# A change to a kernel

A Trainium2 kernel in raw Bass. Each change is traced through the code before it is run; then its result is given, and at the end why.

## The inputs

From the reference program:

~~~python
kernel_name = 'mk_seq_preln_d2_jaxref_r8_146b26'
~~~

The reference program's inputs, by name, type and shape:

~~~text
L0_attn_x: float32 [1, 2048, 128]
L0_attn_w_qkv: float32 [384, 128]
L0_attn_b_qkv: float32 [384]
L0_attn_w_proj: float32 [128, 128]
L0_attn_b_proj: float32 [128]
L0_ffn_w_gate: float32 [352, 128]
L0_ffn_w_up: float32 [352, 128]
L0_ffn_w_down: float32 [128, 352]
L1_attn_w_qkv: float32 [128, 3072]
L1_attn_w_out: float32 [1024, 128]
L1_attn_b_out: float32 [128]
L1_attn_logit_scale: float32 [16, 1, 1]
L1_ffn_ln1_w: float32 [128]
L1_ffn_ln2_w: float32 [128]
L1_ffn_Wq: float32 [128, 128]
L1_ffn_Wk: float32 [128, 32]
L1_ffn_Wv: float32 [128, 32]
L1_ffn_Wo: float32 [128, 128]
L1_ffn_Wr: float32 [128, 8]
L1_ffn_Wg: float32 [8, 128, 256]
L1_ffn_Wu: float32 [8, 128, 256]
L1_ffn_Wd: float32 [8, 256, 128]
~~~

## The kernel

This version passes the check below. Parts that the changes do not touch are left out, as marked.

~~~python
import concourse.bass as bass
from concourse import mybir
from contextlib import ExitStack
from functools import partial
import numpy as np
F32 = mybir.dt.float32
F16 = mybir.dt.float16
BF16 = mybir.dt.bfloat16
U32 = mybir.dt.uint32
ALU = mybir.AluOpType
ACT = mybir.ActivationFunctionType
AX = mybir.AxisListType
P = 128
TOK = 2048
NT = TOK // P
CH = 512
NC = TOK // CH
TPC = CH // P
C = 128
NH = 16
HD = 8
GH = 4
NG = NH // GH
Q4 = 32
# ... lines 25 to 31 left out
RING = 4
# ... lines 33 to 44 left out
        block = ctx.enter_context(nc.Block())
# ... lines 46 to 56 left out
def norm_rows(nc, M, ctx, name, src, dst, subtract_mean):
    def sb(n, shape, dt=F32):
        return ctx.enter_context(nc.sbuf_tensor(name + n, shape, dt))
# ... lines 60 to 90 left out
def two_norms_stage(nc, M, name, weight, loads, loaded, clear):
    with ExitStack() as ctx:
        def sb(n, shape, dt=F32):
            return ctx.enter_context(nc.sbuf_tensor(name + n, shape, dt))
        centred, sq = sb("centred", [P, NT, C]), sb("sq", [P, NT, C])
        tot, mean, var, rstd, dev, t1, t2 = (sb(n, [P, NT]) for n in ("tot", "mean", "var", "rstd", "dev", "t1", "t2"))
        step, to_root, rooted, inv_ready, done, turned, cleared = (
            ctx.enter_context(nc.semaphore(name + n)) for n in (
                "step", "to_root", "rooted", "inv_ready", "done", "turned", "cleared"))
        block = ctx.enter_context(nc.Block())
# ... lines 101 to 153 left out
def norm_stage(nc, M, name, src, dst, dstT, subtract_mean=True, weight=None, loads=(), loaded=None,
               clear=()):
    with ExitStack() as ctx:
        vector, scalar, done = norm_rows(nc, M, ctx, name, src, dst, subtract_mean)
        turned = ctx.enter_context(nc.semaphore(name + "turned"))
        cleared = ctx.enter_context(nc.semaphore(name + "cleared"))
        block = ctx.enter_context(nc.Block())
# ... lines 161 to 194 left out
def local_attention(nc, M, args, norm):
    NQ = 3 * Q4
    SC = float(HD) ** -0.5
    with ExitStack() as ctx:
        def sb(n, shape, dt=F32):
            return ctx.enter_context(nc.sbuf_tensor("la_" + n, shape, dt))
        def sem(n):
            return ctx.enter_context(nc.semaphore("la_" + n))
        wq, wk = sb("wq", [P, NG, NQ]), sb("wk", [P, NG, NQ])
        wv = sb("wv", [P, C])
        wo = sb("wo", [P, NG, C])
# ... lines 206 to 211 left out
        top = sb("top", [P, GH * NT])
# ... lines 213 to 219 left out
        on = sb("on", [P, CH])
# ... lines 221 to 226 left out
        psS = [M.ps[:, n, :] for n in range(3)]
        psB, psO, psD = M.ps[0:Q4, 3, :], M.ps[:, 4, :], M.ps[:, 5, :]
# ... lines 229 to 233 left out
        FIT = CH // KW
        TOPS = [(u, min(u + FIT, GH * NT)) for u in range(0, GH * NT, FIT)]
        NTOP = len(TOPS)
        NS = NC * GH
# ... lines 238 to 242 left out
        def wait(eng, sem, count):
            if count > 0:
                eng.wait_ge(sem, count)
# ... lines 246 to 350 left out
        def values(pe, S):
            g, s = divmod(S, NS)
            c, j = divmod(s, GH)
            K = g * NC + c
            pe.wait_ge(probs, S + 1)
            if j == 0:
                pe.wait_ge(probsB, K + 1)
                wait(pe, o_out, K)
            for i in range(TPC):
                t = c * TPC + i
                nc.tensor.matmul(psO[Q4 * j:Q4 * j + Q4, i * P:(i + 1) * P], v[:, g, t, j, :],
                                 pA[:, S % RING, i * P:(i + 1) * P], start=True, stop=False)
                last = nc.tensor.matmul(psO[Q4 * j:Q4 * j + Q4, (i + 1) * P - Q4:(i + 1) * P], v[0:Q4, g, t + 1, j, :],
                                        pB[:, K % 2, (j * TPC + i) * Q4:(j * TPC + i + 1) * Q4], start=False, stop=True)
            last.then_inc(pv, 1)
# ... lines 366 to 404 left out
        STEPS, CHUNKS = NG * NS, NG * NC
# ... lines 406 to 499 left out
def quantize(link, nc, src, dst, scr, n, keep_next=False):
    nb = n // BLK
    u, b, top, inv = (s[:, 0:m] for s, m in zip(scr, (n, n, nb, nb)))
    def blocks(ap):
        return ap.rearrange("p (a i) -> p a i", i=BLK)
    link(nc.vector.tensor_reduce(top, blocks(src), AX.X, ALU.max, apply_absolute_value=True))
# ... lines 506 to 520 left out
def quantized_ffn(nc, M, args, norm):
    WN = 2 * 3 * P + FF
    with ExitStack() as ctx:
        def sb(n, shape, dt=F32):
            return ctx.enter_context(nc.sbuf_tensor("qf_" + n, shape, dt))
        def sem(n):
            return ctx.enter_context(nc.semaphore("qf_" + n))
# ... lines 528 to 542 left out
        block = ctx.enter_context(nc.Block())
        psX, psY = M.ps[:, 0, :], M.ps[:, 3, :]
        FIRST, REST = range(2), range(2, TPC)
        @block.vector
        def _(dve):
# ... lines 548 to 550 left out
            def rows(c):
# ... lines 552 to 570 left out
            def add(c):
# ... lines 572 to 678 left out
DH = 64
NPAIR = NH // 2
LOG_100 = 4.605170185988092
W_UP = 256.0
K_UP, Q_UP = 256.0, 16.0
SAFE = 60.0
def cosine_attention(nc, M, args, norm):
    with ExitStack() as ctx:
        def sb(n, shape, dt=F32):
            return ctx.enter_context(nc.sbuf_tensor("ca_" + n, shape, dt))
        def sem(n):
            return ctx.enter_context(nc.semaphore("ca_" + n))
        W3 = 3 * P
        KT = NT
        NSTEP = NC * KT
        ND = NSTEP // 2
        DPC = KT // 2
        STEPS = NPAIR * NSTEP
        w_hi, w_lo = sb("w_hi", [P, NPAIR * W3], F16), sb("w_lo", [P, NPAIR * W3], F16)
        x_hi, x_lo = sb("x_hi", [P, TOK], F16), sb("x_lo", [P, TOK], F16)
        wo = sb("wo", [P, NPAIR * P])
# ... lines 700 to 719 left out
        prob = sb("prob", [P, RING, 2, CH])
# ... lines 721 to 723 left out
        on = sb("on", [P, CH])
# ... lines 725 to 729 left out
        psS = [M.ps[:, 2 * b:2 * b + 2, :] for b in range(2)]
        psO = [M.ps[:, 4 + 2 * b, :] for b in range(2)]
        psD = M.ps[:, 5, :]
        psP = M.ps[:, 7, :]
        def wait(eng, sem, count):
            if count > 0:
                eng.wait_ge(sem, count)
# ... lines 737 to 748 left out
        def turned_bank(u, alone):
            bank = M.ps[:, 4 + u % 4, :] if alone else psP
            return bank.bitcast(F16).rearrange("p (j n) -> p j n", j=2)
        def make_pe(pe, n, D, alone=False):
            if D in PROJECT:
# ... lines 754 to 763 left out
                bank, ts, ws = projected(t, alone)[:, 0:W3], slice(t * P, (t + 1) * P), slice(n * W3, (n + 1) * W3)
# ... lines 765 to 785 left out
        def make_act(act, n, D, alone=False):
            b = n % 2
            if D in PROJECT:
                t = PROJECT[D][0] * TPC + PROJECT[D][1]
                bank = projected(t, alone)
                act.wait_ge(qkv, n * NT + t + 1)
                wait(act, normed, n * NC)
                nc.scalar.activation(qk[:, t, :, :].rearrange("p a d -> p (a d)"), bank[:, 0:2 * P], ACT.Copy,
                                     scale=1.0 / W_UP).then_inc(qk_in, 1)
# ... lines 795 to 801 left out
            if D in TURNS:
# ... lines 803 to 805 left out
                bank = turned_bank(2 * c + kind, alone)
# ... lines 807 to 810 left out
        def make_dve(dve, n, D, alone=False):
# ... lines 812 to 836 left out
            if D in TURNS:
                c, kind = TURNS[D]
                bank, cs = turned_bank(2 * c + kind, alone), slice(c * CH, (c + 1) * CH)
                dve.wait_ge(t_in, n * NU + 2 * c + kind + 1)
                if kind == 0:
                    nc.vector.tensor_copy(qhh[b][DH:P, :, cs], bank[0:DH, :, :])
                    nc.vector.tensor_copy(qlo[b][0:DH, cs], bank[DH:P, 0, :])
                    nc.vector.tensor_copy(qlo[b][DH:P, cs], bank[DH:P, 1, :]).then_inc(t_moved, 1)
                else:
                    nc.vector.tensor_copy(khi[b][0:DH, cs], bank[0:DH, 0, :])
                    nc.vector.tensor_copy(khi[b][DH:P, cs], bank[0:DH, 1, :]).then_inc(t_moved, 1)
# ... lines 848 to 853 left out
        def make_pool(pool, n, c, alone=False):
            K = n * NC + c
            ts = slice(c * TPC, (c + 1) * TPC)
            if not alone:
                pool.wait_ge(qk_in, n * NT + (c + 1) * TPC)
                wait(pool, summed, K)
                nc.gpsimd.tensor_tensor(sq[:, :, :, :], qk[:, ts, :, :], qk[:, ts, :, :], ALU.mult).then_inc(squared, 1)
            pool.wait_ge(summed, K + 1)
# ... lines 862 to 868 left out
        def where(G):
            n, s = divmod(G, NSTEP)
            c, kt = divmod(s, KT)
            return n, c, kt, n * NC + c
        def score_whole(pe, G):
            n, c, kt, K = where(G)
            b = n % 2
            wait(pe, probs, G - 1)
# ... lines 877 to 882 left out
        def score_rest(pe, G):
            n, c, kt, K = where(G)
            b = n % 2
            for j in range(2):
                rows = slice(j * DH, (j + 1) * DH)
                last = nc.tensor.matmul(psS[G % 2][:, j, :], khi[b][rows, kt * P:(kt + 1) * P], qlo[b][rows, c * CH:(c + 1) * CH],
                                        start=False, stop=True)
            last.then_inc(scores, 1)
        def values(pe, G):
            n, c, kt, K = where(G)
            pe.wait_ge(probs, G + 1)
            if kt == 0:
                wait(pe, y_read, K - 1)
            for j in range(2):
                last = nc.tensor.matmul(psO[c % 2][j * DH:(j + 1) * DH, :], v[n % 2][:, kt, j * DH:(j + 1) * DH],
                                        prob[:, G % RING, j, :], start=(kt == 0), stop=(kt == KT - 1))
            last.then_inc(pv, 1)
# ... lines 900 to 909 left out
        def project(pe, K):
            n = K // NC
            pe.wait_ge(o_out, K + 1)
            pe.wait_ge(rec_in, K + 1)
            for i in range(TPC):
                for j in range(2):
                    rows = slice(j * DH, (j + 1) * DH)
# ... lines 917 to 939 left out
        def exps(act, G):
            act.wait_ge(scores, G + 1)
            wait(act, pv, G - RING + 1)
            wait(act, added, G - RING + 1)
            nc.scalar.activation(prob[:, G % RING, :, :], psS[G % 2], ACT.Exp, bias=shift[:, 0:1],
                                 scale=1.0 / (K_UP * Q_UP)).then_inc(probs, 1)
        def copy_out(act, K):
            act.wait_ge(pv, (K + 1) * KT)
            wait(act, y_full, K)
            nc.scalar.activation(on[:, :], psO[K % 2], ACT.Copy).then_inc(o_out, 1)
# ... lines 950 to 971 left out
        def accumulate(dve, G):
            n, c, kt, K = where(G)
            a = acc[:, K % 2, :, :]
            dve.wait_ge(probs, G + 1)
            if kt == 0:
                wait(dve, den, K - 1)
                nc.vector.tensor_copy(a, prob[:, G % RING, :, :]).then_inc(added, 1)
            else:
                dve.wait_ge(added, G)
                nc.vector.tensor_tensor(a, a, prob[:, G % RING, :, :], ALU.add).then_inc(added, 1)
# ... lines 982 to 995 left out
        def add_pool(pool, K):
            pool.wait_ge(y_read, K + 1)
            xs = M.X[:, K % NC * TPC:(K % NC + 1) * TPC, :]
            nc.gpsimd.tensor_tensor(xs, xs, yw[:, 0, :, :], ALU.add).then_inc(y_half, 1)
            pool.wait_ge(y_half, K + 1)
            nc.gpsimd.tensor_tensor(xs, xs, yw[:, 1, :, :], ALU.add).then_inc(y_added, 1)
        loads = ((w, "ca_w"), (factor[:, :], "ca_ls"), (bo[:, :], "ca_bo"), (wo[:, :], "ca_wo"))
        norm(loads=[(dst, args[src]) for dst, src in loads], loaded=w_in)
        block = ctx.enter_context(nc.Block())
# ... lines 1005 to 1023 left out
        def _(act):
            act.wait_ge(step, 1)
            nc.scalar.activation(factor[:, :], factor[:, :], ACT.Exp).then_inc(step, 1)
            act.wait_ge(w_in, 64)
            for hi, _, src, up in splits:
                nc.scalar.activation(hi, src, ACT.Copy, scale=up).then_inc(hi_in, 1)
# ... lines 1030 to 1050 left out
        def _(dve):
# ... lines 1052 to 1056 left out
            nc.vector.tensor_reduce(most[:, :], factor[:, :], AX.X, ALU.max).then_inc(step, 1)
            dve.wait_ge(step, 3)
            nc.vector.tensor_scalar(shift[:, :], most[:, :], -1.0, SAFE, ALU.mult, ALU.add).then_inc(step, 1)
# ... lines 1060 to 1072 left out
            nc.vector.tensor_tensor(M.X[:, :, :], M.X[:, :, :], bo[:, :].unsqueeze(1).broadcast_to([P, NT, C]),
                                    ALU.add).then_inc(ready, 1)
            for D in range(ND):
                make_dve(dve, 0, D, alone=True)
            attend_dve(dve)
def causal_attention(nc, M, args, norm):
    SC = float(HD) ** -0.5
    SH = 3 * HD
    with ExitStack() as ctx:
        def sb(n, shape, dt=F32):
            return ctx.enter_context(nc.sbuf_tensor("gq_" + n, shape, dt))
# ... lines 1084 to 1089 stand in the diff
        wv = sb("wv", [P, GH * HD])
        wo = sb("wo", [P, C])
# ... lines 1092 to 1101 stand in the diff
        k = sb("k", [P, TOK], F16)
        v = sb("v", [P, NT, GH, Q4])
        qs = sb("qs", [P, AHEAD, CH], F16)
        part = sb("part", [P, 2, GH, TPC, NC])
# ... lines 1106 to 1123 stand in the diff
        psS = [M.ps[:, 2 * b:2 * b + 2, :] for b in range(2)]
        psO = M.ps[:, 4, :]
        ITEMS = [(0, 0), (0, 1), (1, 0), (1, 1)] + [(c, n) for c in (2, 3) for n in range(NG)] + [(1, 2), (1, 3), (0, 2), (0, 3)]
        NI = len(ITEMS)
        LAST_OF = [max(i for i in range(NI) if ITEMS[i][0] == c) for c in range(NC)]
        STEPS, FIRST, WHOLE = [], [], []
        for i, (c, n) in enumerate(ITEMS):
            FIRST.append(len(STEPS))
            STEPS += [(i, kt, jp) for kt in range((c + 1) * TPC) for jp in range(2)]
            WHOLE.append(len(STEPS) // 2)
        NS = len(STEPS)
        def lo_q(c, kt):
            return max(0, kt * P - c * CH)
        def top_width(t, m):
            return min(CH, (t + 1) * P - m * CH)
        TOPS = []
        for i, (c, n) in enumerate(ITEMS):
            units = [("top", i, t, m, j) for t in range(c * TPC, (c + 1) * TPC) for m in range(c + 1) for j in range(GH)]
            picks = [("pick", c, -1)] if n == 0 else []
            turn = [("turn", i - 1)] if i else []
            TOPS += picks + [("pick", c, n)] + units[:TURN_AFTER] + turn + units[TURN_AFTER:]
        TOPS.append(("turn", NI - 1))
        COST = {"pick": 0, "turn": 450, "o": 560, "back": 690, "project": 690}
        EVENTS, UPTO, TURN_OF, LAST_TOP, O_OF, PICK_OF = [], [], [0] * NI, [0] * NI, [0] * NI, {}
        at_d, at_s, x = 0.0, 0.0, 0
        due = []
        def emit(event):
# ... lines 1151 to 1158 left out
            if event[0] == "pick":
                PICK_OF[event[1:]] = u
            return COST[event[0]] if event[0] != "top" else 80 + 1.04 * top_width(event[2], event[3])
        def ahead(until, turned):
            nonlocal at_d, x
            while at_d < until or (turned is not None and ("turn", turned) not in EVENTS):
                if due and due[0][0] <= at_d:
                    at_d += emit(due.pop(0)[1])
                elif x < len(TOPS):
                    at_d += emit(TOPS[x])
# ... lines 1169 to 1180 stand in the diff
                    due.append((at_s + 6500, ("project", ITEMS[i - 1][0])))
        for _, event in due:
            emit(event)
        for event in TOPS[x:]:
            emit(event)
        BODY = len(EVENTS)
        for event in (("o", NI - 1), ("back", ITEMS[-1][0]), ("project", ITEMS[-1][0])):
            emit(event)
# ... lines 1189 to 1192 left out
        def wait(eng, sem, count):
            if count > 0:
                eng.wait_ge(sem, count)
        def project_qk(pe, c):
            wait(pe, raw_in, 2 * c)
            cs = slice(EXT + c * CH, EXT + (c + 1) * CH)
            for m in range(2):
                for a in range(2):
                    last = nc.tensor.matmul(M.ps[:, 2 * m + a, :], wqk[:, m, a, :], M.xT[:, cs], start=True, stop=True)
                last.then_inc(proj, 1)
# ... lines 1203 to 1213 stand in the diff
            nc.vector.tensor_tensor(lo[:, c, :, :], rot[:, c % 2, :, :], hi[:, c, :, :], ALU.subtract).then_inc(lo_in, 1)
# ... lines 1215 to 1233 stand in the diff
            nc.gpsimd.tensor_tensor(lo[:, c, :, :], rot[:, c % 2, :, :], hi[:, c, :, :], ALU.subtract).then_inc(lo_in, 1)
        def bank_of(u):
            return M.ps[:, 5 + u % 3, :]
        def events_pe(pe, a, e):
            for u in range(a, e):
                what, bank = EVENTS[u][0], bank_of(u)
                if u >= 3:
                    if EVENTS[u - 3][0] == "pick":
                        pe.wait_ge(picked, PICKS[u - 2])
                    else:
                        pe.wait_ge(read, READS[u - 2])
                if what == "pick":
                    _, c, n = EVENTS[u]
                    pe.wait_ge(lo_in, c + 1)
                    w, a_, rows = (pick_q, 0, slice(n * Q4, (n + 1) * Q4)) if n >= 0 else (pick_k, 1, slice(0, Q4))
                    nc.tensor.matmul(bank, w[rows, 0, :], hi[rows, c, a_, :], start=True, stop=False)
                    nc.tensor.matmul(bank, w[rows, 1, :], lo[rows, c, a_, :], start=False, stop=True).then_inc(full, 1)
                elif what == "top":
                    _, i, t, m, j = EVENTS[u]
                    c, n = ITEMS[i]
# ... lines 1254 to 1265 stand in the diff
                    for y in range(TPC):
                        last = nc.tensor.transpose(bank.bitcast(F16)[:, y * P:(y + 1) * P],
                                                   mt[:, i % 2, y, :, :].rearrange("p j r -> p (j r)"), M.identH[:, :])
                    last.then_inc(full, 1)
                elif what == "o":
# ... lines 1271 to 1277 stand in the diff
                    pe.wait_ge(read, READS[O_OF[LAST_OF[c]] + 1])
                    for y in range(TPC):
                        last = nc.tensor.transpose(bank[:, y * P:(y + 1) * P],
                                                   heads[:, c, y, :, :, :].rearrange("p n j d -> p (n j d)"), M.identF[:, :])
                    last.then_inc(full, 1)
                else:
                    pe.wait_ge(read, READS[EVENTS.index(("back", EVENTS[u][1])) + 1])
                    for y in range(TPC):
                        last = nc.tensor.matmul(bank[:, y * P:(y + 1) * P], headsT[:, y * P:(y + 1) * P], wo[:, :],
                                                start=True, stop=True)
                    last.then_inc(full, 1)
        def picks_act(act, a, e):
            for u in range(a, e):
# ... lines 1291 to 1294 left out
                act.wait_ge(full, u + 1)
                if n < 0:
                    nc.scalar.activation(k[:, cs], bank_of(u), ACT.Identity, bias=sixteen[:, 0:1]).then_inc(picked, 1)
                else:
                    nc.scalar.activation(qall[:, n, cs], bank_of(u), ACT.Copy).then_inc(picked, 1)
        def events_dve(dve, a, e):
            for u in range(a, e):
                what, bank = EVENTS[u][0], bank_of(u)
                if what == "pick":
                    continue
                dve.wait_ge(full, u + 1)
# ... lines 1306 to 1318 stand in the diff
                    i = EVENTS[u][1]
                    c, n = ITEMS[i]
                    if i >= AHEAD:
                        dve.wait_ge(scores, FIRST[i - AHEAD + 1])
                    nc.vector.tensor_tensor(qs[:, i % AHEAD, :], qall[:, n, c * CH:(c + 1) * CH], bank.bitcast(F16)[:, 0:CH],
                                            ALU.add).then_inc(read, 1)
                elif what == "o":
                    i = EVENTS[u][1]
                    c, n = ITEMS[i]
                    o_rows = bank.rearrange("p (t j r) -> p t j r", t=TPC, r=Q4)
                    if i:
                        dve.wait_ge(read, READS[O_OF[i - 1] + 1])
                    nc.vector.reciprocal(rden[:, :, :], o_rows[:, :, :, HD]).then_inc(inverted, 1)
                    dve.wait_ge(inverted, i + 1)
                    nc.vector.tensor_tensor(heads[:, c, :, n, :, :], o_rows[:, :, :, 0:HD],
                                            rden[:, :, :].unsqueeze(3).broadcast_to([P, TPC, GH, HD]), ALU.mult).then_inc(read, 1)
                elif what == "back":
                    wait(dve, full, u)
                    nc.vector.tensor_copy(headsT[:, :], bank).then_inc(read, 1)
                else:
                    c = EVENTS[u][1]
                    xs = M.xn[:, c * TPC:(c + 1) * TPC, :].rearrange("p t c -> p (t c)")
                    nc.vector.tensor_tensor(xs, xs, bank, ALU.add).then_inc(read, 1)
        def shifts_dve(dve, i):
            b = i % 2
            dve.wait_ge(topped, i + 1)
            if i >= 2:
                dve.wait_ge(full, TURN_OF[i - 2] + 1)
            t_hi, t_lo = (mt[:, b, :, :, SH + r:SH + r + 1].rearrange("p t j r -> p t (j r)") for r in range(2))
            nc.vector.tensor_scalar(t_hi, top16[:, b, :, :], 1.0 / 16, None, ALU.mult).then_inc(mt_first, 1)
# ... lines 1349 to 1354 stand in the diff
            if i >= 2:
                pool.wait_ge(full, TURN_OF[i - 2] + 1)
            t_hi, t_lo = (mt[:, b, :, :, SH + r:SH + r + 1].rearrange("p t j r -> p t (j r)") for r in range(2))
            nc.gpsimd.tensor_tensor(scaled[:, :, :], top16[:, b, :, :], sixteenth[:, :, :], ALU.mult).then_inc(mt_high, 1)
            nc.gpsimd.tensor_tensor(t_hi, top16[:, b, :, :], sixteenth[:, :, :], ALU.mult).then_inc(mt_high, 1)
            pool.wait_ge(mt_high, 2 * (i - BY_DVE + 1))
            nc.gpsimd.tensor_tensor(t_lo, scaled[:, :, :], t_hi, ALU.subtract).then_inc(mt_ready, 1)
        def score(pe, S):
# ... lines 1363 to 1369 stand in the diff
                pe.wait_ge(raw_in, 2 * NC)
            wait(pe, probs, S - 1)
# ... lines 1372 to 1379 stand in the diff
        def values(pe, B):
# ... lines 1381 to 1406 stand in the diff
                pe.wait_ge(w_in, 16 * len(loads))
                project_qk(pe, 0)
                for t in range(NT):
                    last = nc.tensor.matmul(M.ps[:, 4, t * GH * HD:(t + 1) * GH * HD], M.xT[:, EXT + t * P:EXT + (t + 1) * P],
                                            wv[:, :], start=True, stop=True)
                last.then_inc(vproj, 1)
                project_qk(pe, 1)
                events_pe(pe, 0, 6)
                project_qk(pe, 2)
                events_pe(pe, 6, 12)
                project_qk(pe, 3)
                u = 12
                for S in range(NS):
                    upto = max(u, UPTO[S])
                    half = (u + upto) // 2 if S != FIRST[STEPS[S][0]] else upto
                    events_pe(pe, u, half)
# ... lines 1423 to 1432 stand in the diff
                high_act(act, 0)
                act.wait_ge(vproj, 1)
                nc.scalar.activation(v[:, :, :, 0:HD], M.ps[:, 4, :].rearrange("p (t j d) -> p t j d", t=NT, d=HD), ACT.Copy
                                     ).then_inc(v_in, 1)
                raw_act(act, 1)
                picks_act(act, 0, 6)
                raw_act(act, 2)
                picks_act(act, 6, 12)
                raw_act(act, 3)
                high_act(act, 1)
                u = 12
                for S in range(NS):
                    upto = max(u, UPTO[S])
                    picks_act(act, u, upto)
# ... lines 1447 to 1453 stand in the diff
            def _(pool):
                for c in range(1, NC):
                    rotate_pool(pool, c)
                    if c > 1:
# ... lines 1458 to 1465 stand in the diff
                raw_dve(dve, 0)
                low_dve(dve, 0)
                events_dve(dve, 0, NE_)
NE = 8
FE = 256
def mixture(nc, M, args, norm, out):
    with ExitStack() as ctx:
        def sb(n, shape, dt=F32):
            return ctx.enter_context(nc.sbuf_tensor("mx_" + n, shape, dt))
        def sem(n):
            return ctx.enter_context(nc.semaphore("mx_" + n))
# ... lines 1477 to 1492 left out
        (wr_in, wfree, routed, less, exped, step, gu, silu, prod, y_full, y_read, added, gates_ready, clipped, finished, stored, xh_in,
         xl_in, halved, split) = (sem(n) for n in (
# ... lines 1495 to 1500 left out
        block = ctx.enter_context(nc.Block())
        @block.sync
        def _(sp):
# ... lines 1504 to 1512 left out
            rows = out.rearrange("o (t p) c -> p (o t) c", p=P)
            for c in range(NC):
                sp.wait_ge(finished, c + 1)
                sp.dma_start(rows[:, c * TPC:(c + 1) * TPC, :], M.X[:, c * TPC:(c + 1) * TPC, :]).then_inc(stored, 16)
            sp.wait_ge(stored, 16 * NC)
        @block.tensor
        def _(pe):
# ... lines 1520 to 1524 left out
            def unit(i, e, b, u):
                c, f = divmod(u, FT)
                if u == 0:
                    pe.wait_ge(w_in[b], 32 * i + 32)
                    pe.wait_ge(split, e + 1)
# ... lines 1530 to 1556 left out
        def _(act):
# ... lines 1558 to 1561 left out
            nc.scalar.activation(z[1][:, :, :], z[0][:, :, :], ACT.Exp).then_inc(exped, 1)
            with act.Fori(0, NE // 2) as i:
                for b in range(2):
                    e = 2 * i + b
                    for u in range(NU):
                        act.wait_ge(gu, e * NU + u + 1)
                        act.wait_ge(prod, e * NU + u + 2)
                        nc.scalar.activation(act_g[:, u % 2, :], psG[u % 3][0], ACT.Silu, scale=1.0 / W_UP).then_inc(silu, 1)
        @block.gpsimd
        def _(pool):
            with pool.Fori(0, NE // 2) as i:
                for b in range(2):
# ... lines 1574 to 1577 left out
                    nc.gpsimd.tensor_tensor(w_hi[b][:, :], wgu[b][:, :], zero[:, :].broadcast_to([P, 2 * FE]),
                                            ALU.add).then_inc(halved, 1)
                    pool.wait_ge(halved, 4 * i + 2 * b + 2)
                    nc.gpsimd.tensor_tensor(w_lo[b][:, :], wgu[b][:, :], w_hi[b][:, :], ALU.subtract).then_inc(split, 1)
        @block.vector
        def _(dve):
# ... lines 1584 to 1589 left out
            ahead = (prod, prod, prod, y_read, y_read, wfree, wfree, added)
            for i, s in enumerate(ahead):
                V.memset(m[0][:, :], 0.0).then_inc(s, 1)
                dve.wait_ge(s, ahead[:i + 1].count(s))
# ... lines 1594 to 1604 left out
            for best in range(2):
                top, one = m[2 + best], z[2 + best]
# ... lines 1607 to 1650 left out
            for c in range(NC):
# ... lines 1652 to 1654 left out
                V.tensor_tensor(M.X[:, ts, :], M.X[:, ts, :], total[:, ts, :], ALU.add).then_inc(finished, 1)
# ... lines 1656 to 1661 left out
def store_stage(nc, M, out):
    with ExitStack() as ctx:
        stored = ctx.enter_context(nc.semaphore("stored"))
        block = ctx.enter_context(nc.Block())
        o_v = out.rearrange("o (t p) c -> p (o t) c", p=P)
        @block.sync
        def _(sp):
            for c in range(NC):
                sp.dma_start(o_v[:, c * TPC:(c + 1) * TPC, :], M.X[:, c * TPC:(c + 1) * TPC, :]).then_inc(stored, 16)
# ... lines 1671 to 1673 left out
def build(nc, args, out, stages=99):
    with ExitStack() as ctx:
        M = Memory()
        def sb(n, shape, dt=F32):
            return ctx.enter_context(nc.sbuf_tensor(n, shape, dt))
        M.X = sb("x", [P, NT, C])
        M.xn = sb("xn", [P, NT, C])
        M.hn = sb("hn", [P, NT, C])
        M.ln = sb("ln", [P, 2])
        M.den4 = sb("den4", [P, GH])
        M.xT = sb("xT", [P, NTV * P])
        M.identF = sb("identF", [P, P])
        M.identH = sb("identH", [P, P], F16)
        M.heads4 = sb("heads4", [P, GH])
        M.ps = ctx.enter_context(nc.psum_tensor("ps", [P, 8, CH], F32))
# ... lines 1689 to 1702 left out
def constants():
# ... lines 1704 to 1727 left out
            mt[p, t, :, 2 + (t * P + p) // WIN % 8] = BIG
    k["la_mt"] = mt
    k["den4"] = np.zeros((P, GH), np.float32)
    k["den4"][Q4 * np.arange(GH) + HD, np.arange(GH)] = 1.0
    inv = (np.float32(1.0) / np.float32(10000.0) ** (np.arange(0, HD, 2, dtype=np.float32) / np.float32(HD))).astype(np.float32)
    ang = np.arange(TOK, dtype=np.float32)[:, None] * inv
    cos, sin = np.cos(ang).T, np.sin(ang).T
    k["gq_cos"] = np.tile(np.concatenate([cos, cos]), (NH, 1)).astype(np.float32)
# ... lines 1736 to 1742 stand in the diff
    for p in range(P):
        at = p % Q4 // HD * Q4 + p % HD
        pick_q[p, 0, [at, at + 2 * HD]] = 1.0
        pick_q[p, 1, at + HD] = 1.0
        pick_k[p, 0, [at, at + HD]] = 1.0
# ... lines 1748 to 1754 stand in the diff
    a = {"x": x["L0_attn_x"]}
    w = x["L0_attn_w_qkv"].T
    b = x["L0_attn_b_qkv"]
    def thrice(m):
        m = m.reshape(m.shape[:-1] + (NG, 1, Q4))
        return np.ascontiguousarray(np.broadcast_to(m, m.shape[:-2] + (3, Q4))).reshape(m.shape[:-2][:-1] + (NG, 3 * Q4))
    a["la_wq"], a["la_wk"] = thrice(w[:, 0:C]), thrice(w[:, C:2 * C])
    a["la_wv"] = w[:, 2 * C:]
    a["la_bq"], a["la_bk"] = thrice(b[0:C]).T, thrice(b[C:2 * C]).T
# ... lines 1764 to 1766 left out
    def rows(m):
# ... lines 1768 to 1805 left out
~~~

## The check

Each version is built for the chip and then run in the instruction-level simulator with its race detector on. The run must end, and the outputs must be finite and agree with the reference within bounds. A version can fail by a data race, a semaphore race, a deadlock, NaN or inf, wrong values, a read of memory that it has not written, or a refusal by the build. The simulator fills memory that was never written with NaN and refuses most reads of bytes that still belong to an earlier tile.

## Change 1, to the kernel above

~~~diff
--- before.py
+++ after.py
@@ -1084,6 +1084,9 @@
         def sem(n):
             return ctx.enter_context(nc.semaphore("gq_" + n))
         AHEAD = 6
+        HELD = 8
+        LAG = 5
+        BY_PE = 4
         TURN_AFTER = 6
         BY_DVE = 5
         wqk = sb("wqk", [P, 2, 2, P])
@@ -1092,10 +1095,12 @@
         cos, sin = sb("cos", [P, TOK]), sb("sin", [P, TOK])
         pick_q, pick_k = sb("pick_q", [P, 2, P], F16), sb("pick_k", [P, 2, P], F16)
         sixteen = sb("sixteen", [P, 1])
-        maskq = sb("maskq", [P, P], BF16)
+        later = sb("later", [P, CH])
+        summed = sb("summed", [P, CH], BF16)
+        allowed = sb("allowed", [P, P])
         maskk = sb("maskk", [P, P], BF16)
         identB = sb("identB", [P, P], BF16)
-        raw = sb("raw", [P, NC, 2, 2, CH])
+        raw = sb("raw", [P, NC - 1, 2, 2, CH])
         rot = sb("rot", [P, 2, 2, CH])
         hi, lo = sb("hi", [P, NC, 2, CH], F16), sb("lo", [P, NC, 2, CH], F16)
         qall = sb("qall", [P, NG, TOK], F16)
@@ -1106,18 +1111,18 @@
         top16 = sb("top16", [P, 2, TPC, GH])
         mt = sb("mt", [P, 2, TPC, GH, Q4], F16)
         scaled, sixteenth = sb("scaled", [P, TPC, GH]), sb("sixteenth", [P, TPC, GH])
-        prob = sb("prob", [P, 4, 2, CH])
-        o = sb("o", [P, 4, CH])
+        prob = sb("prob", [P, HELD, 2, CH])
+        o = sb("o", [P, 3, CH])
         rden = sb("rden", [P, TPC, GH])
         heads = sb("heads", [P, NC, TPC, NG, GH, HD])
         headsT = sb("headsT", [P, CH])
         (w_in, proj, raw_in, turning, rotated, hi_in, lo_in, picked, vproj, v_in, full, read, topped, mt_first, mt_high,
-         mt_ready, scores, probs, pv, o_out, inverted) = (
+         mt_ready, scores, probs, pv, o_out, inverted, allowed_in) = (
             sem(n) for n in (
                 "w_in proj raw_in turning rotated hi_in lo_in picked vproj v_in full read topped mt_first mt_high "
-                "mt_ready scores probs pv o_out inverted").split())
+                "mt_ready scores probs pv o_out inverted allowed_in").split())
         loads = ((wqk[:, :, :, :], "gq_wqk"), (cos[:, :], "gq_cos"), (sin[:, :], "gq_sin"), (wv[:, :], "gq_wv"),
-                 (wo[:, :], "gq_wo"), (maskq[:, :], "gq_maskq"), (maskk[:, :], "gq_maskk"), (identB[:, :], "identB"),
+                 (wo[:, :], "gq_wo"), (later[:, :], "gq_later"), (allowed[:, :], "gq_allowed"), (maskk[:, :], "gq_maskk"), (identB[:, :], "identB"),
                  (pick_q[:, :, :], "gq_pick_q"), (pick_k[:, :, :], "gq_pick_k"), (sixteen[:, :], "gq_sixteen"))
         norm(loads=[(dst, args[src]) for dst, src in loads], loaded=w_in,
              clear=((sixteenth[:, :, :], 1.0 / 16), (v[:, :, :, :], 0.0), (v[:, :, :, HD:HD + 1], 1.0), (mt[:, :, :, :, :], 0.0)))
@@ -1169,12 +1174,24 @@
                     x += 1
                 else:
                     break
+        turned_at, at = [], 0.0
+        for event in TOPS:
+            at += COST[event[0]] if event[0] != "top" else 80 + 1.04 * top_width(event[2], event[3])
+            if event[0] == "turn":
+                turned_at.append(at)
+        shifted = 0.0
         for S, (i, kt, jp) in enumerate(STEPS):
-            ahead(at_s, i if S == FIRST[i] else None)
+            if S == FIRST[i]:
+                ahead(at_s, i)
+                shifted = max(shifted, at_d - turned_at[i])
+            if i + 1 < NI:
+                share = (S - FIRST[i]) / (2 * WHOLE[i] - FIRST[i])
+                at_s = max(at_s, shifted + turned_at[i] + share * (turned_at[i + 1] - turned_at[i]))
+            ahead(at_s, None)
             at_s = max(at_s, at_d if S == FIRST[i] else 0)
             UPTO.append(len(EVENTS))
             at_s += 200 + 2 * (CH - lo_q(ITEMS[i][0], kt)) * 0.85
-            if S in FIRST and i:
+            if i and S == FIRST[i] + LAG - 1:
                 due.append((at_s + 2500, ("o", i - 1)))
                 if i - 1 in LAST_OF:
                     due.append((at_s + 4500, ("back", ITEMS[i - 1][0])))
@@ -1203,11 +1220,11 @@
         def raw_dve(dve, c):
             for m, factor in enumerate((cos, sin)):
                 dve.wait_ge(proj, 2 * c + m + 1)
-                nc.vector.tensor_tensor(raw[:, c, m, :, :], M.ps[:, 2 * m:2 * m + 2, :],
+                nc.vector.tensor_tensor(raw[:, c % (NC - 1), m, :, :], M.ps[:, 2 * m:2 * m + 2, :],
                                         factor[:, c * CH:(c + 1) * CH].unsqueeze(1).broadcast_to([P, 2, CH]),
                                         ALU.mult).then_inc(raw_in, 1)
             dve.wait_ge(raw_in, 2 * c + 2)
-            nc.vector.tensor_tensor(rot[:, c % 2, :, :], raw[:, c, 0, :, :], raw[:, c, 1, :, :], ALU.add
+            nc.vector.tensor_tensor(rot[:, c % 2, :, :], raw[:, c % (NC - 1), 0, :, :], raw[:, c % (NC - 1), 1, :, :], ALU.add
                                     ).then_inc(rotated, 1)
         def low_dve(dve, c):
             dve.wait_ge(hi_in, c + 1)
@@ -1215,19 +1232,21 @@
         def raw_act(act, c):
             for m in range(2):
                 act.wait_ge(proj, 2 * c + m + 1)
-                nc.scalar.activation(raw[:, c, m, :, :], M.ps[:, 2 * m:2 * m + 2, :], ACT.Copy).then_inc(raw_in, 1)
+                if c == NC - 1:
+                    act.wait_ge(rotated, 1)
+                nc.scalar.activation(raw[:, c % (NC - 1), m, :, :], M.ps[:, 2 * m:2 * m + 2, :], ACT.Copy).then_inc(raw_in, 1)
         def high_act(act, c):
             act.wait_ge(rotated, c + 1)
             nc.scalar.activation(hi[:, c, :, :], rot[:, c % 2, :, :], ACT.Copy).then_inc(hi_in, 1)
         def rotate_pool(pool, c):
             for m, factor in enumerate((cos, sin)):
                 pool.wait_ge(raw_in, 2 * c + m + 1)
-                nc.gpsimd.tensor_tensor(raw[:, c, m, :, :], raw[:, c, m, :, :],
+                nc.gpsimd.tensor_tensor(raw[:, c % (NC - 1), m, :, :], raw[:, c % (NC - 1), m, :, :],
                                         factor[:, c * CH:(c + 1) * CH].unsqueeze(1).broadcast_to([P, 2, CH]),
                                         ALU.mult).then_inc(turning, 1)
             pool.wait_ge(turning, 2 * c)
             wait(pool, lo_in, c - 1)
-            nc.gpsimd.tensor_tensor(rot[:, c % 2, :, :], raw[:, c, 0, :, :], raw[:, c, 1, :, :], ALU.add
+            nc.gpsimd.tensor_tensor(rot[:, c % 2, :, :], raw[:, c % (NC - 1), 0, :, :], raw[:, c % (NC - 1), 1, :, :], ALU.add
                                     ).then_inc(rotated, 1)
         def low_pool(pool, c):
             pool.wait_ge(hi_in, c + 1)
@@ -1254,12 +1273,8 @@
                     if t == c * TPC and m == 0 and j == 0:
                         pe.wait_ge(picked, max(PICKS[PICK_OF[c, n] + 1], PICKS[PICK_OF[c, -1] + 1]))
                     w, rows = top_width(t, m), slice(j * Q4, (j + 1) * Q4)
-                    diag = m == c
-                    last = nc.tensor.matmul(bank[:, 0:w], qall[rows, n, t * P:(t + 1) * P], k[rows, m * CH:m * CH + w],
-                                            start=True, stop=not diag)
-                    if diag:
-                        last = nc.tensor.matmul(bank[:, w - P:w], identB[:, :], maskq[:, :], start=False, stop=True)
-                    last.then_inc(full, 1)
+                    nc.tensor.matmul(bank[:, 0:w], qall[rows, n, t * P:(t + 1) * P], k[rows, m * CH:m * CH + w],
+                                     start=True, stop=True).then_inc(full, 1)
                 elif what == "turn":
                     i = EVENTS[u][1]
                     pe.wait_ge(mt_ready, i + 1)
@@ -1271,7 +1286,7 @@
                     i = EVENTS[u][1]
                     pe.wait_ge(o_out, i + 1)
                     for y in range(TPC):
-                        last = nc.tensor.transpose(bank[:, y * P:(y + 1) * P], o[:, i % 4, y * P:(y + 1) * P], M.identF[:, :])
+                        last = nc.tensor.transpose(bank[:, y * P:(y + 1) * P], o[:, i % 3, y * P:(y + 1) * P], M.identF[:, :])
                     last.then_inc(full, 1)
                 elif what == "back":
                     c = EVENTS[u][1]
@@ -1306,13 +1321,17 @@
                 if what == "top":
                     _, i, t, m, j = EVENTS[u]
                     c, n = ITEMS[i]
-                    nc.vector.tensor_reduce(part[:, i % 2, j, t % TPC, m:m + 1], bank[:, 0:top_width(t, m)], AX.X, ALU.max,
-                                            negate=True).then_inc(read, 1)
+                    w, best = top_width(t, m), part[:, i % 2, j, t % TPC, m:m + 1]
+                    if m == c:
+                        nc.vector.tensor_tensor_reduce(out=summed[:, 0:w], in0=bank[:, 0:w], in1=later[:, CH - w:CH], scale=1.0,
+                                                       scalar=-3e38, op0=ALU.add, op1=ALU.max, accum_out=best).then_inc(read, 1)
+                    else:
+                        nc.vector.tensor_reduce(best, bank[:, 0:w], AX.X, ALU.max).then_inc(read, 1)
                     if u == LAST_TOP[i]:
                         dve.wait_ge(read, READS[u + 1])
                         wait(dve, mt_ready, i - 1)
                         nc.vector.tensor_reduce(top16[:, i % 2, :, :].rearrange("p t j -> p j t"), part[:, i % 2, :, :, 0:c + 1],
-                                                AX.X, ALU.min).then_inc(topped, 1)
+                                                AX.X, ALU.max).then_inc(topped, 1)
                         if i < BY_DVE:
                             shifts_dve(dve, i)
                 elif what == "turn":
@@ -1349,6 +1368,16 @@
             dve.wait_ge(mt_first, i + 1)
             nc.vector.scalar_tensor_tensor(out=t_lo, in0=top16[:, b, :, :], scalar=1.0 / 16, in1=t_hi, op0=ALU.mult,
                                            op1=ALU.subtract).then_inc(mt_ready, 1)
+        ALLOWED = [0]
+        for i, kt, _ in STEPS:
+            ALLOWED.append(ALLOWED[-1] + (kt >= ITEMS[i][0] * TPC and i >= BY_PE))
+        def mask_pool(pool, S):
+            i, kt, _ = STEPS[S]
+            a = lo_q(ITEMS[i][0], kt)
+            pool.wait_ge(probs, S + 1)
+            block = prob[:, S % HELD, :, a:a + P]
+            nc.gpsimd.tensor_tensor(block, block, allowed[:, :].unsqueeze(1).broadcast_to([P, 2, P]), ALU.min
+                                    ).then_inc(allowed_in, 1)
         def shifts_pool(pool, i):
             b = i % 2
             pool.wait_ge(topped, i + 1)
@@ -1363,7 +1392,7 @@
             i, kt, jp = STEPS[S]
             c, n = ITEMS[i]
             a = lo_q(c, kt)
-            diag = kt >= c * TPC
+            masked = kt >= c * TPC and i < BY_PE
             if S == FIRST[i]:
                 pe.wait_ge(read, READS[TURN_OF[i] + 1])
             if S < 2:
@@ -1372,8 +1401,8 @@
             for jj in range(2):
                 rows = slice((2 * jp + jj) * Q4, (2 * jp + jj + 1) * Q4)
                 last = nc.tensor.matmul(psS[S % 2][:, jj, a:CH], k[rows, kt * P:(kt + 1) * P], qs[rows, i % AHEAD, a:CH],
-                                        start=True, stop=not diag)
-            if diag:
+                                        start=True, stop=not masked)
+            if masked:
                 for jj in range(2):
                     last = nc.tensor.matmul(psS[S % 2][:, jj, a:a + P], identB[:, :], maskk[:, :], start=False, stop=True)
             last.then_inc(scores, 1)
@@ -1381,26 +1410,29 @@
             i, kt, _ = STEPS[2 * B]
             c, n = ITEMS[i]
             a = lo_q(c, kt)
-            pe.wait_ge(probs, 2 * B + 2)
+            if kt >= c * TPC and i >= BY_PE:
+                pe.wait_ge(allowed_in, ALLOWED[2 * B + 2])
+            else:
+                pe.wait_ge(probs, 2 * B + 2)
             if kt == 0:
                 wait(pe, o_out, i)
                 if i == 0:
                     pe.wait_ge(v_in, 1)
             for j in range(GH):
-                last = nc.tensor.matmul(psO[Q4 * j:Q4 * (j + 1), a:CH], v[:, kt, j, :], prob[:, (2 * B + j // 2) % 4, j % 2, a:CH],
+                last = nc.tensor.matmul(psO[Q4 * j:Q4 * (j + 1), a:CH], v[:, kt, j, :], prob[:, (2 * B + j // 2) % HELD, j % 2, a:CH],
                                         start=(kt == 0), stop=(kt == (c + 1) * TPC - 1))
             last.then_inc(pv, 1)
         def exps(act, S):
             i, kt, jp = STEPS[S]
             a = lo_q(ITEMS[i][0], kt)
             act.wait_ge(scores, S + 1)
-            wait(act, pv, S // 2 - 1)
-            nc.scalar.activation(prob[:, S % 4, :, a:CH], psS[S % 2][:, :, a:CH], ACT.Exp, scale=SC).then_inc(probs, 1)
+            wait(act, pv, S // 2 - HELD // 2 + 1)
+            nc.scalar.activation(prob[:, S % HELD, :, a:CH], psS[S % 2][:, :, a:CH], ACT.Exp, scale=SC).then_inc(probs, 1)
         def copy_out(act, i):
             act.wait_ge(pv, WHOLE[i])
-            if i >= 4:
-                act.wait_ge(full, O_OF[i - 4] + 1)
-            nc.scalar.activation(o[:, i % 4, :], psO, ACT.Copy).then_inc(o_out, 1)
+            if i >= 3:
+                act.wait_ge(full, O_OF[i - 3] + 1)
+            nc.scalar.activation(o[:, i % 3, :], psO, ACT.Copy).then_inc(o_out, 1)
         with nc.Block() as block:
             @block.tensor
             def _(pe):
@@ -1423,10 +1455,11 @@
                     score(pe, S)
                     events_pe(pe, half, upto)
                     u = upto
-                    if S % 2 and S >= 3:
-                        values(pe, (S - 3) // 2)
+                    if S % 2 and S >= LAG:
+                        values(pe, (S - LAG) // 2)
                 events_pe(pe, u, BODY)
-                values(pe, NS // 2 - 1)
+                for B in range((NS - LAG + 1) // 2, NS // 2):
+                    values(pe, B)
                 events_pe(pe, BODY, NE_)
             @block.scalar
             def _(act):
@@ -1447,7 +1480,7 @@
                     u = upto
                     exps(act, S)
                     i = STEPS[S][0]
-                    if i and S == FIRST[i]:
+                    if i and S == FIRST[i] + LAG - 2:
                         copy_out(act, i - 1)
                 copy_out(act, NI - 1)
             @block.gpsimd
@@ -1458,8 +1491,13 @@
                         pool.wait_ge(rotated, c + 1)
                         nc.gpsimd.tensor_copy(hi[:, c, :, :], rot[:, c % 2, :, :]).then_inc(hi_in, 1)
                     low_pool(pool, c)
-                for i in range(BY_DVE, NI):
-                    shifts_pool(pool, i)
+                i = BY_DVE
+                for S in range(NS):
+                    while i < NI and LAST_TOP[i] < UPTO[S]:
+                        shifts_pool(pool, i)
+                        i += 1
+                    if ALLOWED[S + 1] > ALLOWED[S]:
+                        mask_pool(pool, S)
             @block.vector
             def _(dve):
                 dve.wait_ge(w_in, 16 * len(loads))
@@ -1736,7 +1774,9 @@
     k["gq_sin"] = np.tile(np.concatenate([-sin, sin]), (NH, 1)).astype(np.float32)
     later = np.arange(P)[None, :] > np.arange(P)[:, None]
     bf = np.dtype("bfloat16")
-    k["gq_maskq"] = np.where(later, -1e30, 0.0).astype(bf)
+    k["gq_later"] = np.zeros((P, CH), np.float32)
+    k["gq_later"][:, CH - P:] = np.where(later, -1e30, 0.0)
+    k["gq_allowed"] = np.where(later.T, 0.0, 3e38).astype(np.float32)
     k["gq_maskk"] = np.where(later.T, -1e30, 0.0).astype(bf)
     k["identB"] = np.eye(P).astype(bf)
     pick_q, pick_k = np.zeros((P, 2, P), np.float16), np.zeros((P, 2, P), np.float16)
@@ -1748,7 +1788,7 @@
         pick_k[p, 1, at + 2 * HD] = 1.0
     k["gq_pick_q"], k["gq_pick_k"] = pick_q, pick_k
     k["gq_sixteen"] = np.zeros((P, 1), np.float32)
-    k["gq_sixteen"].reshape(GH, Q4)[:, 3 * HD:3 * HD + 2] = 16.0
+    k["gq_sixteen"].reshape(GH, Q4)[:, 3 * HD:3 * HD + 2] = -16.0
     k["mx_rank"] = np.broadcast_to(np.arange(NE, 0, -1, dtype=np.float32), (P, NT, NE))
     return k
 def layouts(x):
~~~

### Trace

1. The hunks, in order:
   - New constants: HELD=8, LAG=5, BY_PE=4.
   - `maskq` goes. `later` (fp32 [P,CH]), `summed` (bf16 [P,CH]) and `allowed` (fp32 [P,P]) arrive. `raw` shrinks from 4 to 3 slots.
   - `prob` grows from 4 to 8 slots, `o` shrinks from 4 to 3, semaphore `allowed_in` is added, and the loads change.
   - The schedule builder gets pacing, and "o" becomes due at `FIRST[i] + LAG - 1`.
   - `raw` is indexed `c % (NC - 1)`, with a wait on `rotated` in `raw_act`.
   - PE's top event loses the mask matmul. "o" reads `o[:, i % 3]`.
   - DVE's top event uses `tensor_tensor_reduce` on the diagonal. Signs flip to max.
   - `mask_pool` is new. `score` masks only for i < 4. `values`, `exps` and `copy_out` get new counts and places.
   - The Pool loop interleaves shifts and masks. The constants change, and `gq_sixteen` becomes -16.

2. Space. In bytes per partition, the growth is 2048+1024+512-256-8192+16384-2048 = 9472. The stage's own tensors sum to 160196. The globals give about 34088 if NTV is 17, so 194284. If `norm_rows` holds two [P,NT,C] tiles and seven small ones (16832), the total is 211116 against about 212,800. NTV and the norm tiles are in omitted lines, so the total cannot be formed exactly; nothing printed exceeds the limit.

3. `raw` slot 0 is reused by c=3. Could ACT overwrite it while DVE still reads it for `rot`? `raw_act(3)` waits `rotated >= 1`. Could Pool's increment for c=1 meet that wait first? Pool c=1 needs `raw_in >= 3`, which comes from `raw_act(1)`. ACT issues that after `high_act(act, 0)`, which itself waited `rotated >= 1` when only DVE could have raised it. So the first increment is DVE's, and the slot is free.

4. `prob` ring. `exps(S)` overwrites the slot of S-8, which is in block S//2-4, and needs pv >= S//2-3. The code waits `S // 2 - HELD // 2 + 1` = S//2-3, which matches. At S=8 this is 1. At S=319 it is 156. By then PE has issued values through step 317, B=156, giving 157. No stall is permanent.

5. Values schedule. NS = 32+64+96+128 = 320. Inside the loop, S=5 gives B=0 and S=319 gives B=157. The tail runs `range(158, 160)`. All 160 blocks are issued once.

6. `copy_out(i-1)` sits at FIRST[i]+3 and waits pv = WHOLE[i-1] = FIRST[i]/2. The last such block is issued by PE at S = FIRST[i]+3, after its score. ACT's `exps(FIRST[i]+3)` precedes the copy. PE's values for kt=0 of item i come at FIRST[i]+5 and wait `o_out >= i`. The order is acyclic. The "o" event is appended to `due` after step FIRST[i]+4 and emitted at FIRST[i]+5 at the earliest, after the values it needs.

7. `o` with three slots: `copy_out(i)` waits for the transpose of i-3. For i=3 that "o" was due during item 1, two items of steps earlier. For i=15 the copy is after the loop, and "o" 12 is in the events before BODY. This closes.

8. Pool order. `shifts_pool(i)` precedes `mask_pool(S)` once `LAST_TOP[i] < UPTO[S]`. PE may meet turn i inside step S, needing `mt_ready`, so Pool must have passed mask S-1. That needs probs = S, whose score was issued at the previous PE step. Values at step S need masks up to S-4 only. Turn 15 is forced out by FIRST[15], so every shift is reached in the loop. No cycle.

9. `mask_pool`. `prob` has keys on partitions and queries on columns. `allowed` is 0 where key > query and 3e38 elsewhere, so `min` zeroes exactly the forbidden part, an infinite value included. Operands are SBUF, legal on GpSimd. `values` waits `allowed_in >= ALLOWED[2B+2]`, which follows both halves. `allowed` was loaded before: Pool's earlier `raw_in` waits stem from work after `w_in` = 16*12.

10. Signs. `part` now holds maxima, `top16` is their max, `mt` carries max/16 as high and low parts, and `k` rows hold -16, so the product is -max as before. `qall` has zeros in those rows when tops are formed (`pick_q` fills +0, +HD and +2*HD only). `later[:, CH - w:CH]` puts the mask on the last 128 of w columns: correct for w = 128 to 512. Values hold.

11. Top event on DVE. The new instruction writes `out=summed[:, 0:w]` as well as `accum_out=best`. in0 is PSUM and in1 SBUF, so only one PSUM tensor input: legal. `best` is a separate element per (t, j, m). `summed` is one buffer with no slot index. What orders one write of it after the previous one?

12. For item 0, the first units are t=0, m=0, j=0,1,2,3, all with m == c. Four consecutive events write `summed[:, 0:128]`. Before each, DVE does only `dve.wait_ge(full, u + 1)`. From u = 3 on, PE's event u waits `read >= READS[u - 2]`, or `picked >= PICKS[u - 2]` where event u-3 is a pick, which covers event u-3. So `full` u+1 proves event u-3 complete and says nothing of u-1 or u-2. With banks 5, 6 and 7 all filled ahead, DVE issues u right behind u-1. There is no wait on `read` between them.

13. Does the engine close this? DVE is a FIFO, and the Trainium skill's page on VectorE says a DRAIN separates ops but is not a data-visibility fence, and that a held instruction waits for earlier ones only where quadrants change; here they are the same. It measures stale read-after-write, not write-after-write, so it does not say that two unsynchronised writes are safe. Nothing reads `summed`, so values could not be harmed; only the detector matters.

14. Other printed DVE code orders such pairs. `rden` is rewritten only after `dve.wait_ge(read, READS[O_OF[i - 1] + 1])`. The repeated memsets of `m[0]` each wait on their own semaphore. `accumulate` waits `added >= G`. `scaled` on Pool is ordered through turn i, which lies before LAST_TOP[i+1]. `part` is ordered through the same turn. `summed` is the only rewritten SBUF buffer found whose successive writes no semaphore separates. This is consistent with a detector that counts same-engine completion, but does not prove it.

15. Weighing. Counts, rings, signs and the Pool interleave close. The one open place is write after write on `summed`, met at the first diagonal top events on every schedule, if the detector treats two DVE instructions with no wait between them as unordered. Space is tight but not shown to overflow. The forecast is a data race on `summed`, with a pass the main alternative.

Verdict before the run: it fails with a data race (chance of passing: 45 in 100).

### Result

The version was refused by the build.

~~~text
AssertionError: tensor_tensor on nc.gpsimd: min with in0 dt.float32, in1 dt.float32 and out dt.float32 has no Pool-engine datapath: with a floating-point out the Pool engine runs only pow, or add, subtract and mult on floating-point inputs (neuron-cc: NCC_IBIR766 "the Pool engine only supports pow/add/subtract/mult for float TensorTensor", or NCC_IXCG966 / NCC_IXCG083 when in0 is a 32- or 64-bit integer); use nc.vector.tensor_tensor
  line 1735, in build: causal_attention(nc, M, args, partial(two_norms_stage, nc, M, "n3_", M.ln[:, 0:1]))
  line 1486, in causal_attention: @block.gpsimd
  line 1500, in _: mask_pool(pool, S)
  line 1379, in mask_pool: nc.gpsimd.tensor_tensor(block, block, allowed[:, :].unsqueeze(1).broadcast_to([P, 2, P]), ALU.min
~~~

## Trying a fix

The build refuses `mask_pool`: its `nc.gpsimd.tensor_tensor` asks for `ALU.min` on `prob` and `allowed`, both fp32, with an fp32 output, and Pool runs only pow, add, subtract and mult there. The change's `mask_pool` brings this in; step 9 checked the memory, not the operation. Every other printed Pool `tensor_tensor` uses mult, add or subtract. A repair needs an engine with min. A 0/1 product on Pool would turn an infinite exp of a forbidden key into NaN, so min stays and moves to DVE, placed after the events of its step; Pool returns to its plain shift loop. The printed repeated memsets of `m[0]` wait for each other, so the rewrites of `summed`, the open place of steps 11 to 15, get such a wait too.

~~~diff
--- before.py
+++ after.py
@@ -1324,4 +1324,5 @@
                     w, best = top_width(t, m), part[:, i % 2, j, t % TPC, m:m + 1]
                     if m == c:
+                        wait(dve, read, READS[u])
                         nc.vector.tensor_tensor_reduce(out=summed[:, 0:w], in0=bank[:, 0:w], in1=later[:, CH - w:CH], scale=1.0,
                                                        scalar=-3e38, op0=ALU.add, op1=ALU.max, accum_out=best).then_inc(read, 1)
@@ -1372,10 +1373,10 @@
         for i, kt, _ in STEPS:
             ALLOWED.append(ALLOWED[-1] + (kt >= ITEMS[i][0] * TPC and i >= BY_PE))
-        def mask_pool(pool, S):
+        def mask_dve(dve, S):
             i, kt, _ = STEPS[S]
             a = lo_q(ITEMS[i][0], kt)
-            pool.wait_ge(probs, S + 1)
+            dve.wait_ge(probs, S + 1)
             block = prob[:, S % HELD, :, a:a + P]
-            nc.gpsimd.tensor_tensor(block, block, allowed[:, :].unsqueeze(1).broadcast_to([P, 2, P]), ALU.min
+            nc.vector.tensor_tensor(block, block, allowed[:, :].unsqueeze(1).broadcast_to([P, 2, P]), ALU.min
                                     ).then_inc(allowed_in, 1)
         def shifts_pool(pool, i):
@@ -1492,11 +1493,6 @@
                         nc.gpsimd.tensor_copy(hi[:, c, :, :], rot[:, c % 2, :, :]).then_inc(hi_in, 1)
                     low_pool(pool, c)
-                i = BY_DVE
-                for S in range(NS):
-                    while i < NI and LAST_TOP[i] < UPTO[S]:
-                        shifts_pool(pool, i)
-                        i += 1
-                    if ALLOWED[S + 1] > ALLOWED[S]:
-                        mask_pool(pool, S)
+                for i in range(BY_DVE, NI):
+                    shifts_pool(pool, i)
             @block.vector
             def _(dve):
@@ -1504,5 +1500,11 @@
                 raw_dve(dve, 0)
                 low_dve(dve, 0)
-                events_dve(dve, 0, NE_)
+                u = 0
+                for S in range(NS):
+                    events_dve(dve, u, UPTO[S])
+                    u = UPTO[S]
+                    if ALLOWED[S + 1] > ALLOWED[S]:
+                        mask_dve(dve, S)
+                events_dve(dve, u, NE_)
 NE = 8
 FE = 256
~~~

DVE has min, and the counts of `allowed_in` stay. Events up to `UPTO[S]` need only masks before S, `score(S)` needs none from S on, and `values` at step S asks for masks up to S-4, so the new DVE order should close without a cycle. The added `read` wait counts only earlier DVE work. The build stopped before the vector block, so a refusal of `tensor_tensor_reduce` or another race may still be hidden. Chance of passing: 66 in 100.

The patched version produced NaN or inf.

~~~text
NonfiniteError: dt.float32@ps_set:[[4096, 128], [1, 1024]]_acted has 2 nonfinite elements, 0.00152587890625%
~~~

### A second try, on top of the first

The run shows the first fault gone: the vector block builds, and a fault that the refusal hid now shows. The message names an activation result of 128 by 1024 fp32 from `ps`; 2 of 131072 elements are nonfinite, which is the percentage printed. A full-width `exps` has that shape. For i >= BY_PE the change leaves `score` unmasked, while the shift in `mt` is a maximum over permitted keys only. A forbidden key far above it likely overflows `ACT.Exp` before any `min` on `prob` runs. Step 9 reckoned with an infinite value, but the check refuses it at the activation. The repair must bound scores before the exp and still spare PE: DVE adds -1e30 or 0 to `psS` between `scores` and `exps`; ACT waits for `allowed_in`, and `values` needs only `probs`.

~~~diff
--- before.py
+++ after.py
@@ -1376,7 +1376,7 @@
             i, kt, _ = STEPS[S]
             a = lo_q(ITEMS[i][0], kt)
-            dve.wait_ge(probs, S + 1)
-            block = prob[:, S % HELD, :, a:a + P]
-            nc.vector.tensor_tensor(block, block, allowed[:, :].unsqueeze(1).broadcast_to([P, 2, P]), ALU.min
+            dve.wait_ge(scores, S + 1)
+            block = psS[S % 2][:, :, a:a + P]
+            nc.vector.tensor_tensor(block, block, allowed[:, :].unsqueeze(1).broadcast_to([P, 2, P]), ALU.add
                                     ).then_inc(allowed_in, 1)
         def shifts_pool(pool, i):
@@ -1412,8 +1412,5 @@
             c, n = ITEMS[i]
             a = lo_q(c, kt)
-            if kt >= c * TPC and i >= BY_PE:
-                pe.wait_ge(allowed_in, ALLOWED[2 * B + 2])
-            else:
-                pe.wait_ge(probs, 2 * B + 2)
+            pe.wait_ge(probs, 2 * B + 2)
             if kt == 0:
                 wait(pe, o_out, i)
@@ -1428,4 +1425,5 @@
             a = lo_q(ITEMS[i][0], kt)
             act.wait_ge(scores, S + 1)
+            wait(act, allowed_in, ALLOWED[S + 1])
             wait(act, pv, S // 2 - HELD // 2 + 1)
             nc.scalar.activation(prob[:, S % HELD, :, a:CH], psS[S % 2][:, :, a:CH], ACT.Exp, scale=SC).then_inc(probs, 1)
@@ -1779,5 +1777,5 @@
     k["gq_later"] = np.zeros((P, CH), np.float32)
     k["gq_later"][:, CH - P:] = np.where(later, -1e30, 0.0)
-    k["gq_allowed"] = np.where(later.T, 0.0, 3e38).astype(np.float32)
+    k["gq_allowed"] = np.where(later.T, -1e30, 0.0).astype(np.float32)
     k["gq_maskk"] = np.where(later.T, -1e30, 0.0).astype(bf)
     k["identB"] = np.eye(P).astype(bf)
~~~

Forbidden scores reach the exp near -1e30 and give zero, as the matmul with `maskk` does. `score(S + 2)` waits `probs` S+1, so no PE write meets the DVE add. The new chain, `scores` to `allowed_in` to `probs`, makes ACT wait for DVE events up to `UPTO[S]`; those need exps of earlier steps only, so no cycle appears. The remaining risks are a wait cycle through a left-out line, and values wrong through the new top reduction. Chance of passing: 80 in 100.

The patched version passed the check.

The run confirms both moves together: a DVE add before the exp builds and gives finite, correct values. It was not run on a chip. The patch cures both faults. It gives up masking on Pool and after the exp, so ACT now waits for DVE between score and exp. "A repair needs an engine with min" is too strict: the patched version uses none. No run tested the added wait for `summed` alone, so its need is unproven.

## Why change 1 failed

The rule that decides the build comes from its message: on Pool a floating-point output narrows the operations that `tensor_tensor` may use. The first call reached would be in item 4, (2, 0): its first step is 8+8+16+16 = 48 and `kt >= 8` begins 16 steps later, so S = 64. The builder stops there, whatever the semaphores or data would do.

The second rule is the check's: an activation result must be finite, so a score that could overflow must be bounded before its exponential. Masking the result comes too late for the check, since the simulator already refuses a nonfinite activation result. Before the change both rules were kept: `score` added `maskk` in PSUM through TensorE on every diagonal block, so a forbidden score reached `ACT.Exp` near -1e30, and no mask ran on Pool.

On a chip. The build refuses this version, so no program exists and nothing reaches a chip.

The trace in hindsight. Step 9 went wrong twice. It says "Operands are SBUF, legal on GpSimd", which tests the memory of the operands and never the pair of operation and dtype. The printed code gave a cue, though no proof: `ALU.min` was new on that engine. The step also accepts "an infinite value included". That holds for the `min` itself, but the check looks at the activation that makes the value, as the first try's run showed.

Steps 11 to 15 put the weight on successive writes of `summed`. The missing order was read correctly, but the build stopped first. The patched version waits on `read` before each such write, and change 1 itself, which has no such wait, never got as far as a run, so whether the detector objects is open.

Step 2 names `norm_rows`, while the traceback shows `two_norms_stage`. It also says that the norm tiles are in omitted lines, but those of `two_norms_stage` are printed: two of [P, NT, C] and seven of [P, NT], the 16832 bytes it assumed. The growth of 9472 recounts correctly, and the later runs show that the stage fits.

To carry over. When a change adds a Pool `tensor_tensor`, check the ALU operation together with the dtypes, not only that the operands are in SBUF; by this message a float32 `min` is refused. When a mask moves from before an exponential to after it, check also that the unmasked input cannot overflow.
